# A change to a kernel

A Trainium2 kernel in Tile. Each change is traced through the code before it is run; then its result is given, and at the end why.

## The inputs

From the reference program:

~~~python
kernel_name = 'mk_conv_seq_d4_conv_nhwc256_5b2b37'
~~~

The reference program's inputs, by name, type and shape:

~~~text
x: float32 [4, 64, 256, 256]
L0_conv_z: float32 [1, 256, 33]
L0_conv_Xw1: float32 [33, 64]
L0_conv_Xb1: float32 [64]
L0_conv_Xw2: float32 [64, 64]
L0_conv_Xb2: float32 [64]
L0_conv_Xw3: float32 [64, 64]
L0_conv_Xb3: float32 [64]
L0_conv_Xwo: float32 [64, 64]
L0_conv_Xfreq: float32 [1, 64]
L0_conv_Yw1: float32 [33, 64]
L0_conv_Yb1: float32 [64]
L0_conv_Yw2: float32 [64, 64]
L0_conv_Yb2: float32 [64]
L0_conv_Yw3: float32 [64, 64]
L0_conv_Yb3: float32 [64]
L0_conv_Ywo: float32 [64, 64]
L0_conv_Yfreq: float32 [1, 64]
L0_conv_bias: float32 [64]
L1_conv_v: float32 [2, 1, 1, 256, 256]
L1_conv_conv_w: float32 [2, 64, 64]
L1_conv_tau: float32 [2, 1, 1, 256, 256]
L2_conv_z: float32 [1, 256, 33]
L2_conv_Xw1: float32 [33, 64]
L2_conv_Xb1: float32 [64]
L2_conv_Xw2: float32 [64, 64]
L2_conv_Xb2: float32 [64]
L2_conv_Xw3: float32 [64, 64]
L2_conv_Xb3: float32 [64]
L2_conv_Xwo: float32 [64, 64]
L2_conv_Xfreq: float32 [1, 64]
L2_conv_Yw1: float32 [33, 64]
L2_conv_Yb1: float32 [64]
L2_conv_Yw2: float32 [64, 64]
L2_conv_Yb2: float32 [64]
L2_conv_Yw3: float32 [64, 64]
L2_conv_Yb3: float32 [64]
L2_conv_Ywo: float32 [64, 64]
L2_conv_Yfreq: float32 [1, 64]
L2_conv_bias: float32 [64]
L3_conv_z: float32 [1, 256, 33]
L3_conv_Xw1: float32 [33, 64]
L3_conv_Xb1: float32 [64]
L3_conv_Xw2: float32 [64, 64]
L3_conv_Xb2: float32 [64]
L3_conv_Xw3: float32 [64, 64]
L3_conv_Xb3: float32 [64]
L3_conv_Xwo: float32 [64, 64]
L3_conv_Xfreq: float32 [1, 64]
L3_conv_Yw1: float32 [33, 64]
L3_conv_Yb1: float32 [64]
L3_conv_Yw2: float32 [64, 64]
L3_conv_Yb2: float32 [64]
L3_conv_Yw3: float32 [64, 64]
L3_conv_Yb3: float32 [64]
L3_conv_Ywo: float32 [64, 64]
L3_conv_Yfreq: float32 [1, 64]
L3_conv_bias: float32 [64]
~~~

## The kernel

This version passes the check below.

~~~python
import math
from contextlib import ExitStack
import numpy as np
import concourse.bass as bass
import concourse.tile as tile
from concourse import mybir
from concourse._compat import with_exitstack
F32 = mybir.dt.float32
AF = mybir.ActivationFunctionType
ALU = mybir.AluOpType
PSUM = bass.MemoryType.PSUM
DRAM = bass.MemoryType.DRAM
P = 128
B, C, N = 4, 64, 256
HALF = N // 2
EMB, ORDER = 33, 64
CONV = ("L0_conv_", "L2_conv_", "L3_conv_")
NL = len(CONV)
PERIOD = N + P
REPEATS = 23
GROUPS = 2
NB = B // GROUPS
CI = 4 // NB
M = CI * NB
ROUNDS = C // CI
ROWS = 2 // NB
STEPS = C // ROWS
W = 2 * N
INV_2PI = float(np.float32(1.0 / (2.0 * math.pi)))
ROUND = 12582912.0
C1 = 6.28125
C2 = float(np.float32(round((2.0 * math.pi - C1) * 2**21) / 2**21))
C3 = float(np.float32(2.0 * math.pi - C1 - C2))
PI = float(np.nextafter(np.float32(math.pi), np.float32(0.0)))
@with_exitstack
def conv_haar_kernel(
    ctx: ExitStack, tc: tile.TileContext, x, zT, w1, wbd, cols, decay, bias, haarW, haarH, wcol, wrow, mixT, v, tau, out
):
    nc = tc.nc
    ctx.enter_context(tc.manual_schedule())
    const = ctx.enter_context(tc.tile_pool(name="const", bufs=1))
    dram = ctx.enter_context(tc.tile_pool(name="dram", bufs=1, space=DRAM))
    coef = [dram.tile([C, P, NB, 2, N], F32, tag=f"coef{g}", name=f"coef{g}") for g in range(GROUPS)]
    mixed = [dram.tile([C, P, NB, 2, N], F32, tag=f"mixed{g}", name=f"mixed{g}") for g in range(GROUPS)]
    filt = [dram.tile([P, REPEATS, PERIOD], F32, tag=f"filt{l}", name=f"filt{l}") for l in range(NL)]
    taus = dram.tile([P, 2, 2, N], F32, tag="taus", name="taus")
    def pool(name, bufs, **kw):
        return ctx.enter_context(tc.tile_pool(name=name, bufs=bufs, reuse_waits="tile", **kw))
    ac = pool("ac", 2)
    acps = pool("acps", 4, space=PSUM)
    def big(tag, name, bufs):
        return ac.tile([P, 2 * M, N], F32, tag=tag, name=name, bufs=bufs)
    def image(tag, name, bufs=5):
        return ac.tile([P, 2, N], F32, tag=tag, name=name, bufs=bufs)
    def bank(name):
        return acps.tile([P, 2, N], F32, tag="ps", name=name)
    def load_x(t):
        grp, c0 = t // ROUNDS, t % ROUNDS * CI
        xs = big("in", f"x_{t}", 3)
        for n in range(M):
            src = x[grp * NB + n % NB, c0 + n // NB].rearrange("(k p) j -> p k j", p=P)
            nc.sync.dma_start(xs[:, 2 * n : 2 * n + 2], src)
        return xs
    early = ctx.enter_context(ExitStack())
    mp = early.enter_context(tc.tile_pool(name="mlp", bufs=1))
    mps = early.enter_context(tc.tile_pool(name="mlp_ps", bufs=2, space=PSUM))
    def constant(name, src, shape):
        t = mp.tile(shape, F32, tag=name, name=f"{name}_sb")
        nc.sync.dma_start(t, src)
        return t
    z_sb = constant("z", zT, [EMB, NL, N])
    w1_sb = constant("w1", w1, [EMB, NL, P])
    cols_sb = constant("cols", cols, [P, NL, 4])
    wbd_sb = [constant("wbd0", wbd[:, 0], [P, 3, P])]
    decay_sb = constant("decay", decay, [P, N])
    def network(ls):
        n = len(ls)
        st = {}
        def part(name, width=N, bufs=1):
            return mp.tile([P, n, width], F32, tag=f"{name}{n}", name=f"{name}{ls[0]}", bufs=bufs)
        def layer(d):
            ps = mps.tile([P, n, N], F32, tag="ps", name=f"mlp_ps{ls[0]}{d}")
            u, k = part("u"), part("k")
            for e, l in enumerate(ls):
                if d == 0:
                    nc.tensor.matmul(ps[:, e, :], w1_sb[:, l, :], z_sb[:, l, :], start=True, stop=True)
                else:
                    nc.tensor.matmul(ps[:, e, :], wbd_sb[l][:, d - 1, :], st["h"][:, e, :], start=True, stop=True)
            for e, l in enumerate(ls):
                nc.vector.tensor_scalar(
                    u[:, e, :], ps[:, e, :], cols_sb[:, l, d : d + 1], cols_sb[:, l, 3:4], ALU.add, ALU.mult
                )
            nc.vector.tensor_scalar(k, u, INV_2PI, ROUND, ALU.mult, ALU.add)
            nc.vector.tensor_scalar(k, k, ROUND, None, ALU.subtract)
            for c in (C1, C2, C3):
                nc.vector.scalar_tensor_tensor(u, k, -c, u, ALU.mult, ALU.add)
            nc.vector.tensor_scalar(u, u, PI, -PI, ALU.min, ALU.max)
            st["h"] = part("h", bufs=2)
            nc.scalar.activation(st["h"], u, AF.Sin)
        def last():
            ps = mps.tile([P, n, N], F32, tag="ps", name=f"mlp_out{ls[0]}")
            for e, l in enumerate(ls):
                nc.tensor.matmul(ps[:, e, :], wbd_sb[l][:, 2, :], st["h"][:, e, :], start=True, stop=True)
            padded = part("padded", PERIOD)
            nc.vector.memset(padded, 0.0)
            for e, l in enumerate(ls):
                nc.vector.tensor_tensor(padded[:, e, :N], ps[:, e, :], decay_sb, ALU.mult)
                filters[l] = padded[:, e, :]
        return [lambda d=d: layer(d) for d in range(3)] + [last]
    filters = {}
    QUARTER = C // 4
    def spread(l, q):
        for w in range(2):
            s = slice(w * C + q * QUARTER, w * C + (q + 1) * QUARTER)
            nc.sync.dma_start(filt[l][s], filters[l][s].unsqueeze(1).to_broadcast([QUARTER, REPEATS, PERIOD]))
    def scale_tau():
        wrow_sb = constant("wrow", wrow.partition_broadcast(P), [P, N])
        tau_sb = constant("tau", tau.rearrange("p i h k -> p (i h) k"), [P, 4, N])
        nc.vector.tensor_tensor(tau_sb, tau_sb, wrow_sb.unsqueeze(1).to_broadcast([P, 4, N]), ALU.mult)
        nc.sync.dma_start(taus.rearrange("p i h k -> p (i h) k"), tau_sb)
    first_x = [load_x(0)]
    for p in network([0]):
        p()
    spread(0, 0)
    rest = [lambda q=q: spread(0, q) for q in range(1, 4)]
    rest.append(lambda: wbd_sb.extend(constant(f"wbd{l}", wbd[:, l], [P, 3, P]) for l in (1, 2)))
    rest += network([1, 2])
    rest += [lambda l=l, q=q: spread(l, q) for l in (1, 2) for q in range(4)]
    rest.append(scale_tau)
    haarW_sb = const.tile([P, P], F32, tag="haarW", name="haarW_sb")
    nc.sync.dma_start(haarW_sb, haarW)
    haarH_sb = const.tile([P, 2, P], F32, tag="haarH", name="haarH_sb")
    nc.sync.dma_start(haarH_sb, haarH)
    wcol_sb = const.tile([P, 2], F32, tag="wcol", name="wcol_sb")
    nc.sync.dma_start(wcol_sb, wcol)
    bias_sb = const.tile([P, NL * C], F32, tag="bias", name="bias_sb")
    nc.sync.dma_start(bias_sb, bias.partition_broadcast(P))
    mix_sb = const.tile([P, 2, P], F32, tag="mix", name="mix_sb")
    nc.gpsimd.memset(mix_sb, 0.0)
    for i in range(2):
        for g in range(2):
            s = slice(g * C, (g + 1) * C)
            nc.sync.dma_start(mix_sb[s, i, s], mixT[i])
    def load_toeplitz(l, t, bufs):
        tiles = []
        for e in range(CI):
            c = t % ROUNDS * CI + e
            tile_ = image("toep", f"toep{l}_{t}_{e}", bufs)
            for w in range(2):
                start = (w * C + c) * REPEATS * PERIOD
                src = bass.AP(filt[l].tensor, filt[l].offset + start, [[PERIOD - 8, 16], [PERIOD - 1, 8], [1, N]])
                nc.sync.dma_start(tile_[:, w, :], src)
            tiles.append(tile_)
        return tiles
    def toeplitz(ps, data, t, which):
        for m in range(2):
            cut = bass.ts(m, P)
            nc.tensor.matmul(ps[:, m, :], data[:, 0, cut], t[:, which, :], start=True, stop=False)
            nc.tensor.matmul(ps[:, m, HALF:], data[:, 1, cut], t[:, which, :HALF], start=False, stop=True)
    def forward_free(src, dst, name):
        cur, half = src, HALF
        split = lambda t: t.rearrange("p n (h m) -> p n h m", h=2)
        while half >= 1:
            pair = cur.rearrange("p n (t q) -> p n t q", q=2)
            even, odd = pair[:, :, :, 0], pair[:, :, :, 1]
            if half == 1:
                nc.gpsimd.tensor_tensor(dst[:, :, 0:1], even, odd, ALU.add)
                yield
                nc.gpsimd.tensor_tensor(dst[:, :, HALF : HALF + 1], even, odd, ALU.subtract)
            else:
                m = half // 2
                at = dst.rearrange("p n (h q) -> p n h q", h=2)[:, :, :, m : 2 * m]
                nc.gpsimd.tensor_tensor(at, split(even), split(odd), ALU.subtract)
                yield
                cur = ac.tile([P, 2 * M, half], F32, tag=f"h{half}", name=f"{name}{half}", bufs=1)
                nc.gpsimd.tensor_tensor(cur, even, odd, ALU.add)
            yield
            half //= 2
    def inverse_free(src, dst, name):
        halves = src.rearrange("p n (h q) -> p n h q", h=2)
        cur, half = None, 1
        while half < N:
            o = dst
            if half < HALF:
                o = ac.tile([P, 2 * M, 2 * half], F32, tag=f"h{2 * half}", name=f"{name}{2 * half}", bufs=1)
            if half == 1:
                s, d = src[:, :, 0:1], src[:, :, HALF : HALF + 1]
                even, odd = o[:, :, 0:1], o[:, :, 1:2]
            else:
                m = half // 2
                s, d = cur.rearrange("p n (h m) -> p n h m", h=2), halves[:, :, :, m : 2 * m]
                o2 = o.rearrange("p n (h m q) -> p n h m q", h=2, q=2)
                even, odd = o2[:, :, :, :, 0], o2[:, :, :, :, 1]
            nc.gpsimd.tensor_tensor(even, s, d, ALU.add)
            yield
            nc.gpsimd.tensor_tensor(odd, s, d, ALU.subtract)
            yield
            cur = o
            half *= 2
    def run(ops, count):
        for _ in range(count):
            next(ops, None)
    def phase_a():
        total = GROUPS * ROUNDS
        st = [dict() for _ in range(total + 1)]
        pieces = []
        def load(t):
            if t < total:
                st[t]["x"] = first_x[t] if t < len(first_x) else load_x(t)
                st[t]["toep"] = load_toeplitz(0, t, 4 * CI)
        def rows(t, n):
            s = st[t]
            ps = bank(f"a1ps{n}_{t}")
            toeplitz(ps, s["x"][:, 2 * n : 2 * n + 2], s["toep"][n // NB], 0)
            s["y", n] = image("t0", f"ay{n}_{t}")
            nc.scalar.copy(s["y", n], ps)
        def columns(t, n):
            s = st[t]
            c = t % ROUNDS * CI + n // NB
            if n == 0:
                s["x1"] = big("m0", f"x1_{t}", 2)
            ps = bank(f"a2ps{n}_{t}")
            toeplitz(ps, s["y", n], s["toep"][n // NB], 1)
            cut = slice(2 * n, 2 * n + 2)
            nc.vector.scalar_tensor_tensor(
                s["x1"][:, cut], s["x"][:, cut], bias_sb[:, c : c + 1], ps, ALU.mult, ALU.add
            )
            if n == M - 1:
                s["fw"] = big("m1", f"fw_{t}", 2)
                s["ops"] = forward_free(s["x1"], s["fw"], f"f{t}_")
        def product(t, j):
            s = st[t]
            n, m = j // 2 * 2, j % 2
            if j == 0:
                s["f"] = big("out", f"f_{t}", 2)
            ps = bank(f"a3ps{j}_{t}")
            for e in range(2):
                for k in range(2):
                    nc.tensor.matmul(
                        ps[:, e, bass.ts(k, P)],
                        s["fw"][:, 2 * (n + e) + k, bass.ts(m, P)],
                        haarH_sb[:, k, :],
                        start=True,
                        stop=True,
                    )
            f4 = s["f"].rearrange("p (n m) k -> p n m k", m=2)
            nc.scalar.activation(f4[:, n : n + 2, m, :], ps, AF.Copy, scale=wcol_sb[:, m : m + 1])
        def coarsest(t):
            pairs = st[t]["f"].rearrange("p n (h q) -> p n h q", h=2)[:, :, :, 0]
            sd = ac.tile([P, 2 * M, 2], F32, tag="sd", name=f"sd_{t}", bufs=2)
            nc.gpsimd.tensor_tensor(sd[:, :, 0], pairs[:, :, 0], pairs[:, :, 1], ALU.add)
            nc.gpsimd.tensor_tensor(sd[:, :, 1], pairs[:, :, 0], pairs[:, :, 1], ALU.subtract)
            nc.gpsimd.tensor_copy(pairs, sd)
        def store(t):
            grp, c0 = t // ROUNDS, t % ROUNDS * CI
            for e in range(CI):
                src = st[t]["f"][:, 2 * e * NB : 2 * (e + 1) * NB].rearrange("p (b h) k -> p b h k", h=2)
                nc.sync.dma_start(coef[grp][c0 + e], src)
            st[t].clear()
        def piece(t, j):
            now, last = t < total, t > 0
            if j == 0:
                if t == 0:
                    load(0)
                    load(1)
                load(t + 2)
            if j < M:
                if now:
                    rows(t, j)
                if last:
                    run(st[t - 1]["ops"], 2)
            elif j < 2 * M:
                if now:
                    columns(t, j - M)
                if j == M and t > 1:
                    coarsest(t - 2)
                if j == M + 2 and t > 1:
                    store(t - 2)
            else:
                if last:
                    product(t - 1, j - 2 * M)
                if now:
                    run(st[t]["ops"], 2)
        for t in range(total + 1):
            for j in range(3 * M):
                pieces.append(lambda t=t, j=j: piece(t, j))
        pieces.append(lambda: (coarsest(total - 1), store(total - 1)))
        return pieces
    def phase_b(grp):
        units = 2 * STEPS
        st = [dict() for _ in range(STEPS)]
        un = [dict() for _ in range(units)]
        pieces = []
        def load(s):
            if s >= STEPS:
                return
            d = st[s]
            r0 = s * ROWS
            d["f"] = bp.tile([P, ROWS, NB, W], F32, tag="ft", name=f"ft_{grp}_{s}", bufs=4)
            d["v"] = bp.tile([P, ROWS, 2, W], F32, tag="v", name=f"v_{grp}_{s}", bufs=3)
            d["tau"] = bp.tile([P, ROWS, 2, W], F32, tag="tau", name=f"tau_{grp}_{s}", bufs=3)
            for g in range(2):
                part = slice(g * C, (g + 1) * C)
                rows = slice(g * C + r0, g * C + r0 + ROWS)
                flat = lambda ap: ap.rearrange("r i h k -> (r i h k)").partition_broadcast(C)
                nc.sync.dma_start(
                    d["f"][part].rearrange("p r b w -> p (r b w)"),
                    coef[grp][:, rows].rearrange("c r b h k -> c (r b h k)"),
                )
                nc.sync.dma_start(d["v"][part].rearrange("p r i w -> p (r i w)"), flat(v[rows]))
                nc.sync.dma_start(d["tau"][part].rearrange("p r i w -> p (r i w)"), flat(taus[rows]))
        def data(t):
            return t.rearrange("p r b w -> p (r b) w")
        def weights(t, i):
            return t[:, :, i, :] if ROWS == 2 else t[:, 0, i : i + 1, :].to_broadcast([P, 2, W])
        def mix(u):
            f = data(st[u // 2]["f"])
            un[u]["f4"] = bps.tile([P, 2, W], F32, tag="f4", name=f"f4_{grp}_{u}")
            for j in range(2):
                nc.tensor.matmul(un[u]["f4"][:, j, :], mix_sb[:, u % 2, :], f[:, j, :], start=True, stop=True)
        def multiply(u):
            f4 = un[u]["f4"]
            nc.vector.tensor_tensor(f4, f4, weights(st[u // 2]["v"], u % 2), ALU.mult)
        def sign(u):
            un[u]["m"] = bp.tile([P, 2, W], F32, tag="m", name=f"m_{grp}_{u}", bufs=5)
            nc.scalar.activation(un[u]["m"], un[u]["f4"], AF.Sign)
        def magnitude(u):
            nc.scalar.activation(un[u]["f4"], un[u]["f4"], AF.Abs)
        def less(u):
            f4 = un[u]["f4"]
            nc.vector.tensor_tensor(f4, f4, weights(st[u // 2]["tau"], u % 2), ALU.subtract)
        def threshold(u):
            o = un[u]["f4"] if u % 4 == 3 else un[u]["m"]
            nc.vector.scalar_tensor_tensor(o, un[u]["f4"], 0.0, un[u]["m"], ALU.max, ALU.mult)
        def add(s, which):
            m0 = un[2 * s]["m"]
            if which == 0:
                nc.gpsimd.tensor_tensor(m0, m0, data(st[s]["f"]), ALU.add)
            else:
                st[s]["g"] = bp.tile([P, ROWS, NB, W], F32, tag="gt", name=f"gt_{grp}_{s}", bufs=3)
                if s % 2:
                    nc.vector.tensor_tensor(data(st[s]["g"]), m0, un[2 * s + 1]["f4"], ALU.add)
                else:
                    nc.gpsimd.tensor_tensor(data(st[s]["g"]), m0, un[2 * s + 1]["m"], ALU.add)
        def store(s):
            r0 = s * ROWS
            gt = st[s]["g"]
            if r0 == 0:
                top = gt[:C, 0].rearrange("p b (h k) -> p b h k", h=2)
                sd = bp.tile([C, NB, 2, N], F32, tag="sd", name=f"sd_{grp}", bufs=1)
                nc.vector.tensor_tensor(sd[:, :, 0, :], top[:, :, 0, :], top[:, :, 1, :], ALU.add)
                nc.vector.tensor_tensor(sd[:, :, 1, :], top[:, :, 0, :], top[:, :, 1, :], ALU.subtract)
                nc.vector.tensor_copy(top, sd)
            for g in range(2):
                part = slice(g * C, (g + 1) * C)
                rows = slice(g * C + r0, g * C + r0 + ROWS)
                nc.sync.dma_start(
                    mixed[grp][:, rows].rearrange("c r b h k -> c (r b h k)"), gt[part].rearrange("p r b w -> p (r b w)")
                )
            st[s].clear()
        def piece(u, j):
            s, i = divmod(u, 2)
            if j == 0:
                if u < units:
                    mix(u)
                if 0 < u <= units:
                    less(u - 1)
            elif j == 1:
                if u < units:
                    multiply(u)
                    sign(u)
                if 0 < u <= units:
                    threshold(u - 1)
                    add((u - 1) // 2, 1 - i)
                if i == 0 and s >= 2:
                    store(s - 2)
                    load(s + 2)
            elif u < units:
                magnitude(u)
        def start():
            for s in range(4):
                load(s)
        pieces.append(start)
        for u in range(units + 3):
            for j in range(3):
                pieces.append(lambda u=u, j=j: piece(u, j))
        return pieces
    def phase_c():
        total = GROUPS * ROUNDS
        st = [dict() for _ in range(total)]
        pieces = []
        def load(t):
            if t >= total:
                return
            grp, c0 = t // ROUNDS, t % ROUNDS * CI
            s = st[t]
            s["g"] = big("in", f"g_{t}", 3)
            for e in range(CI):
                dst = s["g"][:, 2 * e * NB : 2 * (e + 1) * NB].rearrange("p (b h) k -> p b h k", h=2)
                nc.sync.dma_start(dst, mixed[grp][c0 + e])
        def filters(t):
            if t < total:
                st[t]["toep"] = [load_toeplitz(l, t, 4 * CI) for l in (1, 2)]
        def sums(t):
            if t < total:
                s = st[t]
                s["ci"] = big("m0", f"ci_{t}", 2)
                s["ops"] = inverse_free(s["g"], s["ci"], f"i{t}_")
        def product(t, n):
            s = st[t]
            ps = bank(f"c1ps{n}_{t}")
            for m in range(2):
                for h in range(2):
                    nc.tensor.matmul(
                        ps[:, m, bass.ts(h, P)], s["ci"][:, 2 * n + h, bass.ts(m, P)], haarW_sb, start=True, stop=True
                    )
            s["y", n] = image("t0", f"cz{n}_{t}")
            nc.scalar.copy(s["y", n], ps)
        def rows(t, l, n):
            s = st[t]
            ps = bank(f"c{l}r{n}_{t}")
            toeplitz(ps, s["y", n], s["toep"][l - 1][n // NB], 0)
            s["half", n] = image("t1", f"ch{l}{n}_{t}")
            nc.scalar.copy(s["half", n], ps)
        def columns(t, l, n):
            s = st[t]
            at = l * C + t % ROUNDS * CI + n // NB
            ps = bank(f"c{l}c{n}_{t}")
            toeplitz(ps, s["half", n], s["toep"][l - 1][n // NB], 1)
            if l == 2:
                if n == 0:
                    s["o"] = big("out", f"o_{t}", 2)
                o = s["o"][:, 2 * n : 2 * n + 2]
            else:
                o = image("t2", f"cy{n}_{t}")
            nc.vector.scalar_tensor_tensor(o, s["y", n], bias_sb[:, at : at + 1], ps, ALU.mult, ALU.add)
            s["y", n] = o
        def store(t):
            grp, c0 = t // ROUNDS, t % ROUNDS * CI
            for n in range(M):
                dst = out[grp * NB + n % NB, c0 + n // NB].rearrange("(k p) j -> p k j", p=P)
                nc.sync.dma_start(dst, st[t]["o"][:, 2 * n : 2 * n + 2])
            st[t].clear()
        def piece(t, j):
            stage, n = divmod(j, M)
            if j == 0:
                if t == 0:
                    load(0)
                    load(1)
                    sums(0)
                    run(st[0]["ops"], 16)
                    filters(0)
                filters(t + 1)
                load(t + 2)
                sums(t + 1)
            if stage == 0:
                product(t, n)
            elif stage % 2:
                rows(t, 1 + stage // 2, n)
            else:
                columns(t, stage // 2, n)
            if j == M + 2 and t > 0:
                store(t - 1)
            if t + 1 < total:
                run(st[t + 1]["ops"], 1)
        for t in range(total):
            for j in range(5 * M):
                pieces.append(lambda t=t, j=j: piece(t, j))
        pieces.append(lambda: store(total - 1))
        return pieces
    def beside(main, side, lead, tail):
        done = 0
        for k, p in enumerate(main):
            p()
            want = len(side) * max(0, k + 1 - lead) // max(1, len(main) - lead - tail)
            for q in side[done:want]:
                q()
            done = max(done, want)
    a, c = phase_a(), phase_c()
    cut_a, cut_c = ROUNDS * 3 * M, ROUNDS * 5 * M
    beside(a[:cut_a], rest, 2, 3 * M)
    early.close()
    bp = pool("b", 2)
    bps = pool("bps", 2, space=PSUM)
    beside(a[cut_a:], phase_b(0), 5 * M, M)
    beside(c[:cut_c], phase_b(1), 2 * M, 10 * M)
    beside(c[cut_c:], [], 0, 0)
def _haar(n):
    m = np.eye(n)
    length = n
    while length > 1:
        e, o = m[:length:2].copy(), m[1:length:2].copy()
        m[: length // 2] = (e + o) * math.sqrt(0.5)
        m[length // 2 : length] = (e - o) * math.sqrt(0.5)
        length //= 2
    return m
def _order():
    at = np.zeros((2, HALF), np.int64)
    for h in range(2):
        at[h, 0] = h
        for q in range(1, HALF):
            m = 1 << (q.bit_length() - 1)
            at[h, q] = m + h * m + q
    return at.reshape(-1)
def _decay():
    t = np.linspace(0.0, 1.0, N, dtype=np.float32)[None, :]
    deltas = np.linspace(math.log(0.01) / 1.5, math.log(0.01) / 0.3, C, dtype=np.float32)[:, None]
    d = np.exp(-t * np.abs(deltas)).astype(np.float32)
    return np.concatenate([d, d / np.float32(2 * N)], axis=0)
def _blocks(a, b):
    m = np.zeros((2 * ORDER, 2 * ORDER), np.float32)
    m[:ORDER, :ORDER] = a
    m[ORDER:, ORDER:] = b
    return m
def kernel(**inputs):
    import concourse.bacc as bacc
    from concourse.bass_utils import run_bass_kernel_spmd
    a = {k: np.asarray(v) for k, v in inputs.items()}
    f = np.ascontiguousarray
    order = _order()
    full = _haar(N)
    w = np.abs(full).max(axis=1)
    v, tau = (
        a[f"L1_conv_{n}"].reshape(2, N, N).transpose(0, 2, 1)[:, order][:, :, order] for n in ("v", "tau")
    )
    by_row = lambda t: f(t.reshape(2, 2, P, N).transpose(2, 0, 1, 3))
    haarH = (w[:, None] * full)[order].reshape(2, P, 2, P)
    haarH = np.stack([haarH[k, :, k].T for k in range(2)], axis=1).astype(np.float32)
    haarH[:, :, 0] = np.abs(haarH[:, :, 0])
    haarW = _haar(P)
    haarW[0] *= math.sqrt(0.5)
    arrays = {
        "x": f(a["x"]),
        "zT": f(np.stack([a[p + "z"].reshape(N, EMB).T for p in CONV], axis=1)),
        "w1": f(np.stack([np.concatenate([a[p + "Xw1"], a[p + "Yw1"]], axis=1) for p in CONV], axis=1)),
        "wbd": f(
            np.stack(
                [np.stack([_blocks(a[p + "X" + w], a[p + "Y" + w]) for w in ("w2", "w3", "wo")], axis=1) for p in CONV],
                axis=1,
            )
        ),
        "cols": f(
            np.stack(
                [
                    np.stack(
                        [np.concatenate([a[p + s + n].reshape(-1) for s in "XY"]) for n in ("b1", "b2", "b3", "freq")],
                        axis=1,
                    )
                    for p in CONV
                ],
                axis=1,
            )
        ),
        "decay": _decay(),
        "bias": f(np.concatenate([a[p + "bias"] for p in CONV])),
        "haarW": haarW.astype(np.float32),
        "haarH": f(haarH),
        "wcol": f(w[order].reshape(2, P).T.astype(np.float32)),
        "wrow": f(w[order].astype(np.float32)),
        "mixT": f(a["L1_conv_conv_w"].transpose(0, 2, 1)),
        "v": by_row(v),
        "tau": by_row(tau),
    }
    nc = bacc.Bacc("TRN2", target_bir_lowering=False, num_devices=1)
    args = [
        nc.dram_tensor(f"in_{n}", m.shape, mybir.dt.from_np(m.dtype), kind="ExternalInput").ap()
        for n, m in arrays.items()
    ]
    args.append(nc.dram_tensor("out", (B, C, N, N), F32, kind="ExternalOutput").ap())
    with tile.TileContext(nc) as tc:
        conv_haar_kernel(tc, *args)
    r = run_bass_kernel_spmd(nc, [{f"in_{n}": m for n, m in arrays.items()}], core_ids=[0])
    return r.results[0]["out"]
~~~

## The check

Each version is built for the chip and then run in the instruction-level simulator with its race detector on. The run must end, and the outputs must be finite and agree with the reference within bounds. A version can fail by a data race, a semaphore race, a deadlock, NaN or inf, wrong values, a read of memory that it has not written, or a refusal by the build. The simulator fills memory that was never written with NaN and refuses most reads of bytes that still belong to an earlier tile. Tile gives a tile its slot at its first write; tiles of one tag take their slots in the order in which the code first writes them, while other ready work may be reordered; a deadlock over slots is found when the kernel is built. The race detector takes semaphore waits and drains, with what follows from them, as order. Queue order serves between TensorE's matmuls and transposes, except in the row-tile case below; on another engine it does not order a compute instruction's write after an earlier compute instruction's read, whatever the distance. It also counts as data races, when nothing orders them, two engines on one PSUM bank and 32-partition quadrant, reads included; two matmuls from different row tiles of one tiling mode into one bank and quadrant; and two Pool instructions in which different Q7 cores both read or both write the same 16 partitions, the cores being counted from each operand's start partition. A wait on an engine's compute instruction covers its earlier compute instructions. Most reads of SBUF or PSUM bytes last written under another tensor's name are refused, padding included.

## Change 1, to the kernel above

~~~diff
--- before.py
+++ after.py
@@ -34,7 +34,7 @@
 PI = float(np.nextafter(np.float32(math.pi), np.float32(0.0)))
 @with_exitstack
 def conv_haar_kernel(
-    ctx: ExitStack, tc: tile.TileContext, x, zT, w1, wbd, cols, decay, bias, haarW, haarH, wcol, wrow, mixT, v, tau, out
+    ctx: ExitStack, tc: tile.TileContext, x, zT, w1, wbd, cols, decay, bias, haarW, haarH, wcol, wrow, mixT, first, v, tau, out
 ):
     nc = tc.nc
     ctx.enter_context(tc.manual_schedule())
@@ -136,11 +136,9 @@
     bias_sb = const.tile([P, NL * C], F32, tag="bias", name="bias_sb")
     nc.sync.dma_start(bias_sb, bias.partition_broadcast(P))
     mix_sb = const.tile([P, 2, P], F32, tag="mix", name="mix_sb")
-    nc.gpsimd.memset(mix_sb, 0.0)
-    for i in range(2):
-        for g in range(2):
-            s = slice(g * C, (g + 1) * C)
-            nc.sync.dma_start(mix_sb[s, i, s], mixT[i])
+    nc.sync.dma_start(mix_sb, mixT)
+    first_sb = const.tile([P, 2], F32, tag="first", name="first_sb")
+    nc.sync.dma_start(first_sb, first)
     def load_toeplitz(l, t, bufs):
         tiles = []
         for e in range(CI):
@@ -258,34 +256,34 @@
                 nc.sync.dma_start(coef[grp][c0 + e], src)
             st[t].clear()
         def piece(t, j):
-            now, last = t < total, t > 0
             if j == 0:
                 if t == 0:
                     load(0)
                     load(1)
                 load(t + 2)
             if j < M:
-                if now:
-                    rows(t, j)
-                if last:
+                rows(t, j)
+                if t > 0:
                     run(st[t - 1]["ops"], 2)
             elif j < 2 * M:
-                if now:
-                    columns(t, j - M)
+                columns(t, j - M)
                 if j == M and t > 1:
                     coarsest(t - 2)
                 if j == M + 2 and t > 1:
                     store(t - 2)
             else:
-                if last:
+                if t > 0:
                     product(t - 1, j - 2 * M)
-                if now:
+                if t < total - 1:
                     run(st[t]["ops"], 2)
-        for t in range(total + 1):
+        for t in range(total):
             for j in range(3 * M):
                 pieces.append(lambda t=t, j=j: piece(t, j))
-        pieces.append(lambda: (coarsest(total - 1), store(total - 1)))
-        return pieces
+        t = total - 1
+        last = [lambda: (coarsest(t - 1), store(t - 1), run(st[t]["ops"], 16))]
+        last += [lambda j=j: product(t, j) for j in range(M)]
+        last.append(lambda: (coarsest(t), store(t)))
+        return pieces, last
     def phase_b(grp):
         units = 2 * STEPS
         st = [dict() for _ in range(STEPS)]
@@ -299,16 +297,14 @@
             d["f"] = bp.tile([P, ROWS, NB, W], F32, tag="ft", name=f"ft_{grp}_{s}", bufs=4)
             d["v"] = bp.tile([P, ROWS, 2, W], F32, tag="v", name=f"v_{grp}_{s}", bufs=3)
             d["tau"] = bp.tile([P, ROWS, 2, W], F32, tag="tau", name=f"tau_{grp}_{s}", bufs=3)
-            for g in range(2):
-                part = slice(g * C, (g + 1) * C)
-                rows = slice(g * C + r0, g * C + r0 + ROWS)
-                flat = lambda ap: ap.rearrange("r i h k -> (r i h k)").partition_broadcast(C)
-                nc.sync.dma_start(
-                    d["f"][part].rearrange("p r b w -> p (r b w)"),
-                    coef[grp][:, rows].rearrange("c r b h k -> c (r b h k)"),
-                )
-                nc.sync.dma_start(d["v"][part].rearrange("p r i w -> p (r i w)"), flat(v[rows]))
-                nc.sync.dma_start(d["tau"][part].rearrange("p r i w -> p (r i w)"), flat(taus[rows]))
+            nc.sync.dma_start(d["f"].rearrange("p r b w -> p (r b w)"), rows_of(coef[grp], r0))
+            for name, src in (("v", v), ("tau", taus)):
+                flat = bass.AP(src.tensor, src.offset + r0 * 2 * W, [[0, C], [C * 2 * W, 2], [1, ROWS * 2 * W]])
+                nc.sync.dma_start(d[name].rearrange("p r i w -> p (r i w)"), flat)
+        def rows_of(ap, r0):
+            return ap.rearrange("c (g r) b h k -> c g r (b h k)", g=2)[:, :, r0 : r0 + ROWS].rearrange(
+                "c g r e -> c g (r e)"
+            )
         def data(t):
             return t.rearrange("p r b w -> p (r b) w")
         def weights(t, i):
@@ -346,17 +342,13 @@
             r0 = s * ROWS
             gt = st[s]["g"]
             if r0 == 0:
-                top = gt[:C, 0].rearrange("p b (h k) -> p b h k", h=2)
-                sd = bp.tile([C, NB, 2, N], F32, tag="sd", name=f"sd_{grp}", bufs=1)
-                nc.vector.tensor_tensor(sd[:, :, 0, :], top[:, :, 0, :], top[:, :, 1, :], ALU.add)
-                nc.vector.tensor_tensor(sd[:, :, 1, :], top[:, :, 0, :], top[:, :, 1, :], ALU.subtract)
-                nc.vector.tensor_copy(top, sd)
-            for g in range(2):
-                part = slice(g * C, (g + 1) * C)
-                rows = slice(g * C + r0, g * C + r0 + ROWS)
-                nc.sync.dma_start(
-                    mixed[grp][:, rows].rearrange("c r b h k -> c (r b h k)"), gt[part].rearrange("p r b w -> p (r b w)")
-                )
+                top, low = (gt[:, 0].rearrange("p b (h k) -> p b h k", h=2)[:, :, h, :] for h in range(2))
+                d = bp.tile([P, NB, N], F32, tag="sd", name=f"sd_{grp}", bufs=1)
+                one, sign_ = first_sb[:, 0:1], first_sb[:, 1:2]
+                nc.vector.tensor_scalar(d, top, one, None, ALU.mult)
+                nc.vector.scalar_tensor_tensor(top, low, one, top, ALU.mult, ALU.add)
+                nc.vector.scalar_tensor_tensor(low, low, sign_, d, ALU.mult, ALU.add)
+            nc.sync.dma_start(rows_of(mixed[grp], r0), gt.rearrange("p r b w -> p (r b w)"))
             st[s].clear()
         def piece(u, j):
             s, i = divmod(u, 2)
@@ -365,13 +357,12 @@
                     mix(u)
                 if 0 < u <= units:
                     less(u - 1)
+                    threshold(u - 1)
+                    add((u - 1) // 2, 1 - i)
             elif j == 1:
                 if u < units:
                     multiply(u)
                     sign(u)
-                if 0 < u <= units:
-                    threshold(u - 1)
-                    add((u - 1) // 2, 1 - i)
                 if i == 0 and s >= 2:
                     store(s - 2)
                     load(s + 2)
@@ -444,12 +435,6 @@
         def piece(t, j):
             stage, n = divmod(j, M)
             if j == 0:
-                if t == 0:
-                    load(0)
-                    load(1)
-                    sums(0)
-                    run(st[0]["ops"], 16)
-                    filters(0)
                 filters(t + 1)
                 load(t + 2)
                 sums(t + 1)
@@ -463,11 +448,17 @@
                 store(t - 1)
             if t + 1 < total:
                 run(st[t + 1]["ops"], 1)
+        def start():
+            load(0)
+            load(1)
+            filters(0)
+            sums(0)
+        first = [start] + [lambda: run(st[0]["ops"], 2)] * 8
         for t in range(total):
             for j in range(5 * M):
                 pieces.append(lambda t=t, j=j: piece(t, j))
         pieces.append(lambda: store(total - 1))
-        return pieces
+        return first, pieces
     def beside(main, side, lead, tail):
         done = 0
         for k, p in enumerate(main):
@@ -476,14 +467,20 @@
             for q in side[done:want]:
                 q()
             done = max(done, want)
-    a, c = phase_a(), phase_c()
+    (a, a_last), (c_first, c) = phase_a(), phase_c()
     cut_a, cut_c = ROUNDS * 3 * M, ROUNDS * 5 * M
     beside(a[:cut_a], rest, 2, 3 * M)
     early.close()
     bp = pool("b", 2)
     bps = pool("bps", 2, space=PSUM)
-    beside(a[cut_a:], phase_b(0), 5 * M, M)
-    beside(c[:cut_c], phase_b(1), 2 * M, 10 * M)
+    beside(a[cut_a : -6 * M], phase_b(0), 5 * M, 0)
+    beside(a[-6 * M : -2 * M], c_first[:1], 2 * M, M)
+    beside(a[-2 * M :], c_first[1:], 0, 0)
+    main = a_last[:1] + c[:M]
+    for pair in zip(c[M : 2 * M], a_last[1:]):
+        main += pair
+    main += a_last[M + 1 :] + c[2 * M : cut_c]
+    beside(main, phase_b(1), 5 * M, 10 * M)
     beside(c[cut_c:], [], 0, 0)
 def _haar(n):
     m = np.eye(n)
@@ -529,6 +526,10 @@
     haarH[:, :, 0] = np.abs(haarH[:, :, 0])
     haarW = _haar(P)
     haarW[0] *= math.sqrt(0.5)
+    mix = np.zeros((C, 2, 2, C, 2), np.float32)
+    for g in range(2):
+        mix[:, g, :, :, g] = a["L1_conv_conv_w"].transpose(2, 0, 1)
+    odd = np.arange(P) % 2
     arrays = {
         "x": f(a["x"]),
         "zT": f(np.stack([a[p + "z"].reshape(N, EMB).T for p in CONV], axis=1)),
@@ -557,7 +558,8 @@
         "haarH": f(haarH),
         "wcol": f(w[order].reshape(2, P).T.astype(np.float32)),
         "wrow": f(w[order].astype(np.float32)),
-        "mixT": f(a["L1_conv_conv_w"].transpose(0, 2, 1)),
+        "mixT": f(mix.reshape(P, 2, P)),
+        "first": f(np.stack([1.0 - odd, 2.0 * odd - 1.0], axis=1).astype(np.float32)),
         "v": by_row(v),
         "tau": by_row(tau),
     }
~~~

### Trace

1. Hunks in order.
- Signature: new input `first` between `mixT` and `v`.
- Constants: `mix_sb` becomes one DMA instead of a memset and four DMAs; new `first_sb` [128, 2].
- Phase A: the drain round becomes the list `last`, and round 63 no longer runs its Haar ops.
- Phase B loads: one DMA each for `ft`, `v` and `tau`; partition becomes 2c+g, where it was 64g+c.
- Phase B store: row 0 is fixed by masks, tag `sd` becomes [128, 2, 256], and one DMA goes out.
- Phase B piece: `threshold` and `add` move to j == 0.
- Phase C: the opening work becomes `first` = start plus eight runs.
- Driver: new slices and a new interleave.
- Host: `mix`, `odd`, `first`.

2. Constants of the trip: GROUPS=2, so NB=2, CI=2, M=4, ROUNDS=32, ROWS=1, STEPS=64, W=512. A phase A round has 12 pieces and a phase C round has 20.

3. Arguments. `args` follows the order of `arrays`: ..., wrow, mixT, first, v, tau. The signature has the same order. `first` is float32 [128, 2], and `first_sb` is written by a DMA before any read.

4. Mix matrix. `mix[:, g, :, :, g]` uses only integers and slices, so it has shape [in, i, out], and `transpose(2, 0, 1)` of [i, out, in] gives that. Reshaped to (128, 2, 128), the row is 2·in+g and the column 2·out+g, with zeros across g. That is the contraction of the new partition order, and every byte of `mix_sb` is written by the single DMA, so the lost memset leaves no hole.

5. Load addresses. `rows_of(coef, r0)` is [64, 2, 1024]: c, then g, with the row g·64+r0. Destination partition 2c+g follows that walk. For `v`, a row has 2·2·256 = 1024 elements = 2·W, and g steps C·2·W = 64 rows. Counts 64·2·1024 equal 128·1024. Is a [128, 1024] tile against a three-dimensional DRAM pattern accepted? `load_toeplitz` already gives `[[PERIOD - 8, 16], [PERIOD - 1, 8], [1, N]]` to a [128, 256] slice, so the DRAM side may be factored while the SBUF side keeps its partition dim. The store has the same form reversed; its SBUF side is plain `gt.rearrange("p r b w -> p (r b w)")`, with dim 0 stepping partitions.

6. Row 0 fix. Even partitions (g=0) have one=1, sign=-1; odd ones have 0 and +1. `d` = top·one. top = low·one + top: the sum on even, unchanged on odd. low = low·sign + d: top-low on even, low on odd. The old top survives in `d` before top is overwritten. All are VectorE ops over 128 partitions from partition 0, with [128, 1] fp32 scalars. Tile orders the read-after-write chain.

7. Moved threshold and add. For piece(u, 0): `mix(u)`, `less(u-1)`, `threshold(u-1)`, `add`. `magnitude(u-1)` was issued at piece(u-1, 2) and `sign(u-1)` at piece(u-1, 1), so the inputs exist. Slot f4 has two buffers; `mix(u)` takes the slot of u-2, whose last readers came at piece(u-1, 0). At u=128 the last unit is finished without a mix. For s odd, unit 2s+1 satisfies u % 4 == 3, so `add` reads the f4 that `threshold` wrote. `gt`: add(s) at piece(2s+2, 0), store(s) at piece(2s+4, 1); two live of three.

8. Phase B input slots. `start` makes four loads over three `v` slots, so the fourth waits on `multiply(1)` and its tau on `less(1)`, with SP blocked behind. Could the unblocking work need a later DMA? In group 0 the main list has 360 pieces, divisor 340, side 394: start falls at k=20, multiply(1) at k=25, less(1) at k=26. Phase A rows at k=24 use toeplitz tiles loaded two rounds earlier. In group 1, main is 1+4+8+1+632 = 646, divisor 586: start at k=21, less(1) at k=31, meaning c[25]. Round 1's filters and g_1 were issued before c[15]. No cycle.

9. Are coef rows stored before phase B reads them? store(31) is in round 33, j=6, hence k=18, before start at 20. For group 1, the store of round 63 is `a_last[5]`, main index 13, before k=21.

10. Is mixed[1] complete before phase C loads it? load(32) is issued at c[600], main index 606. At k=605, x=586 and want=394, so all side pieces are out, store(63) included. For mixed[0], phase_b(0) ends at k=359, a[743]; c start comes at k=11 of the next slice, after a[755].

11. Phase C opening. g_0, g_1 reuse the "in" slots of x_61 and x_62, whose `columns` ended at round 62 j=7. Four toeplitz tiles take slots of rounds 60 and 61; filters(1), at c[0], takes 62 and 63, after all of a.

12. Tags `h2`..`h128` have one buffer and serve both transforms. Could forward and inverse interleave? Forward 62 has 16 ops: eight in round 62 and eight in round 63 j<4. Inverse 0 runs its 16 at round 63 j=4..11, beside pieces that no longer call `run`. Forward 63 runs its 16 in `a_last[0]`, and inverse 1 begins at c[0]. They are disjoint.

13. Tag m0: `ci_0` is created before `x1_63`, but a slot is given at the first write. x1_63 is written at j=4, ci_0 at op 15, j=11, so ci_0 takes x1_62's slot, long read. ci_1 follows forward 63's read of x1_63. Tag `out`: f_63 takes f_61, stored in round 63; o_0 and o_1 take f_62 and f_63, stored at main indices 0 and 13, before c[16]. Zip yields four pairs, and `a_last[M + 1 :]` is the final store; nothing is dropped.

14. Space. Pool ac: 72 KiB big, 30 KiB images, 16 KiB toeplitz, about 8 KiB h, so about 126. Pool b: 16+12+12+20+12+2 = 74 KiB, 2 KiB less than before. `first_sb` adds 8 bytes before padding, so the total falls. PSUM stays at 4+4 banks.

15. Weighing. Layout, masks, slot order and cross-phase DRAM order all close. The riskiest access is load(32) of `mixed[1]`, one main piece after the side list ends; `beside(main, phase_b(1), 5*M, 10*M)` closes it at k=605. The forecast is a pass, with residual doubt over the builder's acceptance of the new DMA patterns.

Verdict before the run: it passes the check (chance of passing: 84 in 100).

### Result

The version passed the check. It also gave the right result on a Trainium2 chip.

## Why change 1 passed

A near version deadlocked:

~~~text
DeadlockException: Deadlock detected!
Tile f63_4_9635 (needed by I-9636, InstTensorTensor from kernel.py::174) is waiting for a slot of tag 'h4' of pool 'ac' (bufs=1); all of that tag's slots are held by i0_4_9619.
If the tiles on a line above must be live at the same time, raise bufs= for their tag or give some of them another tag.
  line 567, in kernel: with tile.TileContext(nc) as tc:
~~~

From that version to this one (the hunks that bear on the fault; 3 others are left out):

~~~diff
--- before.py
+++ after.py
@@ -276,13 +273,16 @@
                     store(t - 2)
             else:
-                if last:
+                if t > 0:
                     product(t - 1, j - 2 * M)
-                if now:
+                if t < total - 1:
                     run(st[t]["ops"], 2)
-        for t in range(total + 1):
+        for t in range(total):
             for j in range(3 * M):
                 pieces.append(lambda t=t, j=j: piece(t, j))
-        pieces.append(lambda: (coarsest(total - 1), store(total - 1)))
-        return pieces
+        t = total - 1
+        last = [lambda: (coarsest(t - 1), store(t - 1), run(st[t]["ops"], 16))]
+        last += [lambda j=j: product(t, j) for j in range(M)]
+        last.append(lambda: (coarsest(t), store(t)))
+        return pieces, last
     def phase_b(grp):
         units = 2 * STEPS
@@ -454,5 +454,5 @@
             filters(0)
             sums(0)
-        first = [start] + [lambda: None] * 3 + [lambda: run(st[0]["ops"], 2)] * 8
+        first = [start] + [lambda: run(st[0]["ops"], 2)] * 8
         for t in range(total):
             for j in range(5 * M):
@@ -474,7 +474,12 @@
     bp = pool("b", 2)
     bps = pool("bps", 2, space=PSUM)
-    beside(a[cut_a : -9 * M], phase_b(0), 5 * M, 0)
-    beside(a[-9 * M :], c_first, 2 * M, 0)
-    beside(c[:cut_c], phase_b(1), 2 * M, 10 * M)
+    beside(a[cut_a : -6 * M], phase_b(0), 5 * M, 0)
+    beside(a[-6 * M : -2 * M], c_first[:1], 2 * M, M)
+    beside(a[-2 * M :], c_first[1:], 0, 0)
+    main = a_last[:1] + c[:M]
+    for pair in zip(c[M : 2 * M], a_last[1:]):
+        main += pair
+    main += a_last[M + 1 :] + c[2 * M : cut_c]
+    beside(main, phase_b(1), 5 * M, 10 * M)
     beside(c[cut_c:], [], 0, 0)
 def _haar(n):
~~~

The easiest place to break is the set of tags `h2` to `h128`. Each has `bufs=1`, and both `forward_free` and `inverse_free` use them, one in falling and the other in rising size. Here the two never overlap. Forward 62 ends in round 63 at j=3. Inverse 0 fills j=4 to 11 through `beside(a[-2 * M :], c_first[1:], 0, 0)`. The guard `if t < total - 1:` keeps forward 63 out, and `run(st[t]["ops"], 16)` in `a_last[0]` runs it afterwards, before c[0] starts inverse 1.

The near version ran forward 63 from round 63, j=8, through round 64, j=3, while `beside(a[-9 * M :], c_first, 2 * M, 0)` issued inverse 0 from the same point. By count, `i0_4` is written at k=21, `f63_8` at k=23 and `f63_4` is due at k=24. The message says `f63_4_9635` waits for `h4`, held by `i0_4_9619`. The reader that would free `i0_4` writes `i0_8`, later in k=24, and needs `h8`; `f63_8` holds that until `f63_4` is written. The `h8` half is likely; the message names only `h4`.

The message gives the rule: with `bufs=1`, a slot must be freed before the next tile of its tag. The kernel before the change was safe because inverse 0 ran wholly in phase C's first piece.

The trace in hindsight. The forecast was right. Step 12 decided it: it asks whether forward and inverse could interleave on the one-buffer tags and places forward 62, inverse 0, forward 63 and inverse 1 in disjoint spans, which is what the near version lacked. The recounts hold: start at k=20 and k=21, 646 main pieces with divisor 586, 394 side pieces ended at k=605, and 74 KiB in pool b. Step 15 named load(32) of `mixed[1]` as the riskiest access; the near version's run shows the shared `h` tags were a closer danger. The result settles the doubt over the builder accepting the factored DMA patterns, and the chip run gave the right values with them.

To carry over. When a change overlaps two generators that share tags with `bufs=1` in opposite size order, list their first writes piece by piece and check that one ends before the other starts.
